# A change to a kernel

A Trainium2 kernel in raw Bass. Each change is traced through the code before it is run; then its result is given, and at the end why.

## The inputs

From the reference program:

~~~python
kernel_name = 'mk_decoder_postln_d1_seqx_r4_0fdf3f'
~~~

The reference program's inputs, by name, type and shape:

~~~text
x: float32 [8, 512, 256]
ctx_512: float32 [8, 1024, 128]
L0_attn_W_qkv: float32 [256, 3072]
L0_attn_RF: float32 [16, 64, 64]
L0_attn_W_out: float32 [1024, 256]
L0_attn_b_out: float32 [256]
L0_xattn_Wk: float32 [256, 256]
L0_xattn_bk: float32 [256]
L0_xattn_Wq: float32 [256, 256]
L0_xattn_bq: float32 [256]
L0_xattn_Wv: float32 [256, 256]
L0_xattn_bv: float32 [256]
L0_xattn_Wck: float32 [128, 256]
L0_xattn_bck: float32 [256]
L0_xattn_Wcq: float32 [256, 256]
L0_xattn_bcq: float32 [256]
L0_xattn_Wcv: float32 [128, 256]
L0_xattn_bcv: float32 [256]
L0_xattn_Wp: float32 [256, 256]
L0_xattn_bp: float32 [256]
L0_ffn_gate_w: float32 [8, 256]
L0_ffn_gate_b: float32 [8]
L0_ffn_w1: float32 [8, 1024, 256]
L0_ffn_b1: float32 [8, 1024]
L0_ffn_w2: float32 [8, 256, 1024]
L0_ffn_b2: float32 [8, 256]
~~~

## The kernel

This version passes the check below. Parts that the changes do not touch are left out, as marked.

~~~python
import numpy as np
import concourse.bass as bass
from concourse import mybir
from contextlib import ExitStack
F32 = mybir.dt.float32
F32R = mybir.dt.float32r
BF16 = mybir.dt.bfloat16
I32 = mybir.dt.int32
U32 = mybir.dt.uint32
ALU = mybir.AluOpType
ACT = mybir.ActivationFunctionType
AX = mybir.AxisListType
P = 128
B, T, C = 8, 512, 256
NT = T // P
KC = C // P
LH, LD = 16, 64
# ... lines 18 to 36 left out
JOBS = [
    ("g0", "A", 0, ("rank",)), ("ksum", "D", 1, ("kf2",)), ("norm", "D", 2, ("gate",)), ("g1", "A", 3, ("kf3",)),
    ("bc0", "D", 0, ("g0",)), ("bc1", "D", 1, ("ksum",)), ("kc0", "B", 2, ("norm",)), ("kv", "A", 3, ("g1",)),
    ("bc2", "D", 0, ("bc0",)), ("bc3", "D", 1, ("bc1",)), ("m0", "A", 2, ("kc0",)), ("m1", "A", 3, ("kv",)),
    ("attn0", "D", 0, ("bc2",)), ("attn1", "D", 1, ("bc3",)), ("vc0", "A", 2, ("m0",)), ("vc1", "A", 3, ("m1",)),
    ("kc1", "B", 0, ("attn0",)), ("x1a", "A", 1, ("attn1",)), ("x1b", "D", 1, ("attn1",)), ("qc0", "B", 2, ("vc0",)), ("q0", "B", 3, ("vc1",)),
    ("k0", "B", 0, ("kc1",)), ("v", "A", 2, ("qc0",)), ("qc1", "A", 3, ("q0",)), ("q1", "A", 3, ("q0",)),
    ("k1", "A", 2, ("v",)), ("qf0", "A", 3, ("qc1", "q1")), ("qf1", "A", 2, ("k1",)),
    ("qf2", "A", 2, ()), ("yT", "A", 3, ()), ("proj0", "D", 0, ()), ("proj1", "D", 0, ()), ("qf3", "A", 1, ()),
    ("kf0", "A", 2, ("qf2",)), ("kf1", "A", 3, ("yT",)), ("x2T", "A", 0, ("proj0", "proj1")), ("gate", "D", 2, ("kf0",)),
    ("kf2", "A", 1, ("qf3",)), ("rank", "D", 0, ("x2T",)), ("kf3", "A", 3, ("kf1",))]
NQF = 4
NJ = len(JOBS)
JN = {name: n for n, (name, _, _, _) in enumerate(JOBS)}
WHO = {name: who for name, who, _, _ in JOBS}
SLOT = {name: slot for name, _, slot, _ in JOBS}
FORMER = {name: former for name, _, _, former in JOBS}
HALF = {"x1a": 0, "x1b": 1, "qc1": 0, "q1": 1, "proj0": 0, "proj1": 1}
ACT_AT = {name: sum(who in "AB" for _, who, _, _ in JOBS[:n + 1]) for name, n in JN.items()}
DVE_AT = {name: sum(who in "DB" for _, who, _, _ in JOBS[:n + 1]) for name, n in JN.items()}
N_ACT, N_DVE = ACT_AT["kf3"], DVE_AT["kf3"]
STAGED = {"kc0": (0, 0, ("qc1", "q1")), "kc1": (1, 0, ("q0", "k1")), "qc0": (0, 0, ("kc0",)), "q0": (1, 0, ("kc1",)),
          "k0": (0, T, ("kc0",)), "qc1": (0, 0, ("qc0",)), "q1": (0, T, ("k0",)), "k1": (1, T, ("kc1",))}
POOL_LOW = ("qc1", "q1", "k1")
LAST_STAGED = ("q0", "qc1", "q1", "k1")
ST = {n: 16 * (2 if n[0] == "q" else 1) for n in STAGED}
HB = 2
PAIRS = XH // HB
# ... lines 65 to 71 left out
NU = NSELF + NTC
E_COLS = [512, 512, 256] + [BANK] * NTC
NMU = 2 * NT + len(MAX_SELF)
MBANKS = 3
# ... lines 76 to 84 left out
FIRST_PARTS = [("k1", 0), ("qf0", 0), ("qf0", 1), ("qf1", 0), ("qf1", 1)]
PARTS = {"qf0": 2, "qf1": 2, "qf2": 2, "qf3": 2, "kf2": 2}
def heads_order():
# ... lines 88 to 100 left out
    for name, part in FIRST_PARTS:
        order += take(3)
        order.append(("part", name, part))
    order += take(MAXES + AHEAD - 3 * len(FIRST_PARTS))
    turns, late = [], []
    steps = PAIRS * NU
    for k in range(0, steps + BEHIND, 2):
# ... lines 108 to 112 left out
        for m in weighed:
            if m % NU == 0 and m and order[-1] == ("keep", m // NU - 1, 0):
                late.append(m)
                continue
# ... lines 117 to 121 left out
        order += [("exp", *divmod(m, NU)) for m in (k, k + 1) if m < steps]
        order += [("weigh", *divmod(m, NU)) for m in late]
        late = []
    assert not maxima
    return order + [("part", "qf2", 0)] + turns + [("part", "qf2", 1)]
ORDER = heads_order()
RING = [e for e in ORDER if e[0] in ("max", "row", "turn")]
# ... lines 129 to 135 left out
assert NTILE % 2 == 1
# ... lines 137 to 142 left out
assert NTILE * TILE >= B * T + E * (TILE - 1) - (TILE - 1)
def decoder(nc, x, xT, ctxT, wqkT, wv_l, rf, w_out, b_out, wk, bk, wq, bq, wv, bv, wck, bck, wcq, bcq,
            wcv, bcv, wp, bp, gate_wT, gate_b, w1T, b1p, w2T, b2, ident_d, mask_qk, mask_kq, sel_d, fold_d,
            tri_d, iota_d, number_d, out, nb=B):
    xs = nc.dram_tensor("xs", [NTILE, TILE, CR], F32, kind="Internal").ap()
    ctx = ExitStack()
    with ctx:
# ... lines 150 to 155 left out
        with nc.sbuf_tensor("w2s", [P, E * NHC * C], F32) as w2s, \
                nc.sbuf_tensor("w1s0", [P, KC, HID], F32) as w1s0, nc.sbuf_tensor("w1s1", [P, KC, HID], F32) as w1s1:
            pass
        w1s = [w1s0, w1s1]
        attentions(nc, x, xT, ctxT, wqkT, wv_l, rf, w_out, b_out, wk, bk, wq, bq, wv, bv, wck, bck,
                   wcq, bcq, wcv, bcv, wp, bp, gate_wT, gate_b, w2T, ident_d, mask_qk, mask_kq, sel_d, fold_d,
                   tri_d, iota_d, number_d, ident, eid, w2s, w1s, b1s, w1T, b1p, s_moved, s_w2, s_w, xs, nb)
        experts(nc, ident, eid, w2s, w1s, b1s, s_moved, s_w2, s_w, xs, w1T, b1p, b2, out)
def attentions(nc, x, xT, ctxT, wqkT, wv_l, rf, w_out, b_out, wk, bk, wq, bq, wv, bv, wck, bck,
               wcq, bcq, wcv, bcv, wp, bp, gate_wT, gate_b, w2T, ident_d, mask_qk, mask_kq, sel_d, fold_d,
               tri_d, iota_d, number_d, ident, eid, w2s, w1s, b1s, w1T, b1p, s_moved, s_w2, s_w, xs, nb):
    scr_k = {name: nc.dram_tensor(f"scr_{name}", [PAIRS, HB, XD, 2, w], F32, kind="Internal").ap()
             for name, w in (("k", T), ("kc", TC_))}
    scr_q = {name: nc.dram_tensor(f"scr_{name}", [PAIRS, HB, XD, 2, 2, T], F32, kind="Internal").ap()
             for name in ("q", "qc")}
    ctx = ExitStack()
    with ctx:
# ... lines 173 to 185 left out
        with nc.sbuf_tensor("den", [P, T], F32) as den, nc.sbuf_tensor("rhi", [P, T], F32R) as rhi, \
                nc.sbuf_tensor("rT", [P, T], F32R) as rT:
            pass
        with nc.sbuf_tensor("whole", [P, len(POOL_LOW), T], F32) as whole:
            pass
        hk.append(sb("hk4", [P, T + TC_], F32R))
        with nc.sbuf_tensor("big_c", [P, 4 * LR], F32) as big_c:
# ... lines 193 to 196 left out
        with nc.sbuf_tensor("big_b", [P, NT * LR], F32) as big_b:
# ... lines 198 to 241 left out
        with nc.sbuf_tensor("x1T", [P, KC, T], F32) as x1T:
# ... lines 243 to 252 left out
        yT_s = g_s[:, :, 0:T]
# ... lines 254 to 295 left out
        s_x = sem("s_x")
        s_ctx = sem("s_ctx")
# ... lines 298 to 301 left out
        s_tile = sem("s_tile")
        s_act = sem("s_act")
# ... lines 304 to 328 left out
        def cur(b, per, k):
            return b * per + (per + k)
# ... lines 331 to 337 left out
        assert NZ * P * BLANKS == NTILE * TILE
        @block.sync
        def _(sp):
# ... lines 341 to 353 left out
            def load_x(b):
                sp.dma_start(x_s[:], x[b].rearrange("(i p) c -> p i c", p=P)).then_inc(s_x, 16)
                sp.dma_start(xT_s[:], xT[b].rearrange("(k p) t -> p k t", p=P)).then_inc(s_x, 16)
            def load_context(b):
                sp.dma_start(ctxT_s[:], ctxT[b]).then_inc(s_ctx, 16)
            load_x(0)
            load_context(0)
# ... lines 361 to 428 left out
                             src.unsqueeze(1).broadcast_to([rows, 2, cols])).then_inc(done, 16)
            def load_queries(name, p, at, done):
                sp.dma_start(hq[p % SLOTS][:, at:at + T].bitcast(F32),
                             scr_q[name][p].rearrange("a r w d t -> (a r w d) t")).then_inc(done, 16)
            def load_cross_keys(p):
                load_keys("kc", p, T, s_cross[p % SLOTS])
            def load_cross_queries(p):
                load_queries("qc", p, T, s_cross[p % SLOTS])
# ... lines 437 to 457 stand in the diff
                stored(b, ("qc0",))
                for p in range(EARLY):
                    load_cross_queries(p)
                stored(b, ("q0", "k0"))
                for p in range(EARLY):
                    load_self(p)
                for n in ("qc1", "q1", "k1"):
                    store(b, n)
                sp.sem_inc(s_pace, 1)
                for p in range(EARLY, PAIRS):
                    if p == PAIRS // 2:
                        stored(b, ("kc1", "qc1", "q1", "k1"))
                    if p >= PAIRS // 2:
                        free_slot(b, p)
# ... lines 472 to 477 stand in the diff
                             w2T[e].rearrange("(k p) c -> p k c", p=P)).then_inc(s_w2, 16)
# ... lines 479 to 486 stand in the diff
            pool.sem_inc(s_xb, 2)
            pool.sem_inc(s_cut, PAIRS * NSELF)
            nc.gpsimd.iota(rowno[:], [[0, 1]], base=0, channel_multiplier=1).then_inc(s_rows, 1)
            pool.wait_ge(s_rows, 1)
            pool.wait_ge(s_const, 16 * LOADS)
            pool.wait_ge(s_setup, 4)
            xs_rows = xs.rearrange("t r c -> (t r) c")
            def first_sum():
                nc.gpsimd.tensor_tensor(psum01, phik[:, 0, :], phik[:, 1, :], ALU.add).then_inc(s_psum, 1)
# ... lines 496 to 502 stand in the diff
                    last = nc.gpsimd.tensor_tensor(xb[:, i, :], x_s[:, i, :], bo_bc[:], ALU.add)
                last.then_inc(s_xb, 1)
                pool.wait_ge(s_tile, cur(b, NJ, JN["attn1"] + 1))
                pool.sem_inc(s_past, 1)
                nc.gpsimd.memset(vca[:, :, :, XD:VW], 1.0).then_inc(s_vone, 1)
                pool.wait_ge(s_ln, cur(b, 2, 1))
                for i in range(NT):
                    last = nc.gpsimd.tensor_tensor(xb[:, i, :], x1[:, i, 0:C], bp_bc[:], ALU.add)
                last.then_inc(s_xb, 1)
                for n, name in enumerate(POOL_LOW):
                    stg, at, _ = STAGED[name]
                    pool.wait_ge(s_act, cur(b, N_ACT, ACT_AT[name]))
                    nc.gpsimd.tensor_tensor(stage[:, stg, 1, at:at + T], whole[:, n, :],
                                            stage[:, stg, 0, at:at + T].bitcast(F32), ALU.subtract).then_inc(s_low, 1)
                for p in range(PAIRS):
                    for n in range(NSELF):
                        k = p * NU + n
                        pool.wait_ge(s_exp, cur(b, NEXP, k + 1))
                        pool.sem_inc(s_past, 1)
                        for j, col in EXP_SELF[n]:
                            block = es[:, k % ERING, :].rearrange("p (a c) -> p a c", a=HB)[:, :, col:col + P]
# ... lines 524 to 531 stand in the diff
                    nc.gpsimd.indirect_dma_start(
                        xs_rows, bass.IndirectOffsetOnAxis(slot[:, i:i + 1], 0), x1[:, i, :], None,
# ... lines 534 to 539 stand in the diff
            pe.sem_inc(s_ring, NRING)
            pe.sem_inc(s_sc, NEXP)
            pe.sem_inc(s_av, NEXP)
            pe.wait_ge(s_rf, 32)
            for q in range(2):
                for n in range(2):
                    pe.wait_ge(s_wqk[2 * q + n], 16)
                    for c in range(2):
                        for j in range(n * WJ, (n + 1) * WJ):
                            last = mm(ps[2 * q + c][:, j * P:(j + 1) * P], wqkT_s[:, q * NPAIR + j, c * P:(c + 1) * P],
                                      rfbd[:, j, :], start=True, stop=True)
                        if n == 1:
                            last.then_inc(s_wprod, 1)
            def ready(b, name, act=None, dve=None, hold=False):
                n = JN[name]
                a = [ACT_AT[f] - (JN[f] > n) * N_ACT for f in FORMER[name] if WHO[f] == "A"]
                d = [DVE_AT[f] - (JN[f] > n) * N_DVE for f in FORMER[name] if WHO[f] != "A"]
                a += [ACT_AT[act]] if act else []
                d += [DVE_AT[dve]] if dve else []
                if a:
                    pe.wait_ge(s_act, cur(b, N_ACT, max(a)))
                if d:
                    pe.wait_ge(s_dve, cur(b, N_DVE, max(d)))
                if hold:
                    pe.sem_inc(s_pace, 1)
                if name in HALF:
                    return ps[SLOT[name]][:, HALF[name] * BANK:(HALF[name] + 1) * BANK]
                return ps[SLOT[name]]
            def job(b, name, fill, act=None, dve=None, hold=False):
                fill(ready(b, name, act, dve, hold)).then_inc(s_tile, 1)
            def part(b, name, n, fill):
                last = fill(ready(b, name) if n == 0 else ps[SLOT[name]], (n,))
                if n == PARTS[name] - 1:
                    last.then_inc(s_tile, 1)
            def ring_slot(b, entry):
                n = RING_AT[entry]
                if n >= MBANKS:
                    kind, p, _ = former = RING[n - MBANKS]
                    if kind == "row":
                        pe.wait_ge(s_mrow, cur(b, PAIRS, p + 1))
                    else:
                        pe.wait_ge(s_red, cur(b, NRED, RED_AT[former]))
# ... lines 582 to 596 left out
                                      start=False, stop=half == 1)
                else:
                    t, half = divmod(n, 2)
                    last = mm(pb, hq[i][at, T + t * P:T + (t + 1) * P],
                              hk[i][at, T + half * BANK:T + (half + 1) * BANK], start=True, stop=True)
                last.then_inc(s_ring, 1)
            def maxima_rows(b, p):
                pb = ring_slot(b, ("row", p, 0))
                pe.wait_ge(s_max, cur(b, PAIRS, p + 1))
                for t in range(NT):
                    last = tr(pb[:, t * P:(t + 1) * P], mpad[:, t, :], ident[:])
                last.then_inc(s_ring, 1)
            def exp_scores(b, p, n):
                i, k = p % SLOTS, p * NU + n
                if n == 0:
                    pe.wait_ge(s_mrow, cur(b, PAIRS, p + 1))
                if k == 0:
                    pe.wait_ge(s_act, cur(b, N_ACT, ACT_AT["qf1"]))
                pe.wait_ge(s_exp, cur(b, NEXP, k - 1))
                pb = [eslot[k % 2][:, a * BANK:(a + 1) * BANK] for a in range(HB)]
                rows = [slice(a * HROW, (a + 1) * HROW) for a in range(HB)]
                w = int(n >= NSELF)
                neg = [minus[at, w:w + 1].broadcast_to([HROW, P]) for at in rows]
                if n < NSELF:
                    for j, col in EXP_SELF[n]:
                        w = T - j * P
                        for a, at in enumerate(rows):
                            mm(pb[a][:, col:col + w], hk[i][at, j * P:(j + 1) * P], hq[i][at, j * P:T],
                               start=True, stop=False)
                        for a, at in enumerate(rows):
                            last = mm(pb[a][:, col:col + w], neg[a], mrow[p % 2][at, j * P:T], start=False, stop=True)
                else:
                    j = n - NSELF
                    for a, at in enumerate(rows):
                        mm(pb[a], hk[i][at, T + j * P:T + (j + 1) * P], hq[i][at, T:2 * T], start=True, stop=False)
                    for a, at in enumerate(rows):
                        last = mm(pb[a], neg[a], mrow[p % 2][at, :], start=False, stop=True)
                last.then_inc(s_sc, 1)
            def weigh(b, p, n):
# ... lines 636 to 645 left out
                for j, col in (EXP_SELF[n] if own else [(n - NSELF, 0)]):
                    first = j if own else 0
                    for f in range(2):
                        tiles = [t for t in (f, f + 2) if t >= first]
                        if not tiles:
                            continue
# ... lines 652 to 668 left out
            def qfeat(i):
                def fill(t, halves=(0, 1)):
                    for a in halves:
                        j = 2 * i + a
                        for c in range(KC):
                            last = mm(t[:, a * T:(a + 1) * T], wqf[:, c, j * P:(j + 1) * P],
                                      xT_s[:, c, :], start=c == 0, stop=c == KC - 1)
                    return last
                return fill
            def kfeat(i):
                def fill(t, halves=(0, 1)):
                    for half in halves:
                        for c in range(KC):
                            last = mm(t[:, half * 512:(half + 1) * 512], xT_s[:, c, i * P:(i + 1) * P],
                                      wkf[:, c, half * 512:(half + 1) * 512], start=c == 0, stop=c == KC - 1)
                    return last
                return fill
            pe.wait_ge(s_x, 32)
            pe.wait_ge(s_setup, 3)
            for n in range(2 * NQF):
                if n >= NQF:
                    pe.wait_ge(s_relu, n - NQF + 1)
                (qfeat(n) if n < NQF else kfeat(n - NQF))(ps[n % NQF]).then_inc(s_early, 1)
            pe.wait_ge(s_const, 16 * LOADS)
            pe.wait_ge(s_setup, 4)
            pe.wait_ge(s_relu, NQF + 1)
            pe.wait_ge(s_fold, 1)
            for c in range(KC):
                last = mm(ps[0][:, 0:C], bv_c[:, 0, c:c + 1].broadcast_to([P, P]), wp_s[:, c, :], start=c == 0, stop=c == KC - 1)
# ... lines 698 to 704 stand in the diff
                            if m == 0 and i == NT - 1:
                                pe.wait_ge(s_act, cur(b, N_ACT, 0))
                            for half in range(2):
                                last = mm(t[:, half * 512:(half + 1) * 512], x_s[:, i, m * P:(m + 1) * P],
                                          phik[:, i, half * 512:(half + 1) * 512], start=i == 0, stop=i == NT - 1)
                        return last
                    return fill
                pe.wait_ge(s_act, cur(b, N_ACT, ACT_AT["kf2"] - N_ACT))
                job(b, "g0", gprod(0))
# ... lines 714 to 718 left out
                job(b, "ksum", fsum)
# ... lines 720 to 725 left out
                job(b, "norm", normprod, dve="ksum")
                job(b, "g1", gprod(1))
# ... lines 728 to 735 left out
                def kcprod(m):
                    def fill(t):
                        for half in range(2):
                            last = mm(t[:, half * 512:(half + 1) * 512], wck_s[:, m * P:(m + 1) * P],
                                      ctxT_s[:, half * 512:(half + 1) * 512], start=True, stop=True)
                        return last
                    return fill
                def mprod(k):
                    def fill(t):
                        for first in range(2):
                            for s in range(2):
                                n = 2 * s + first
                                for a in range(2):
                                    at, j = head_half(4 * k + n, a), 4 * k + n
                                    last = mm(t[a * LD:(a + 1) * LD, n * C:(n + 1) * C], kvh[at, j, :], wo[at, j, :],
                                              start=True, stop=True)
                        return last
                    return fill
                def spread(k):
                    def fill(t):
                        for a in range(2):
                            last = mm(t[:, a * T:(a + 1) * T], sel[:, 2 * k + a, :], rT[:], start=True, stop=True)
                        return last
                    return fill
                job(b, "bc0", spread(0), dve="norm")
                job(b, "bc1", spread(1))
                pe.wait_ge(s_ctx, (b + 1) * 16)
                job(b, "kc0", kcprod(0))
                job(b, "kv", kvprod, act="g1")
                job(b, "bc2", spread(2))
                job(b, "bc3", spread(3))
                job(b, "m0", mprod(0), act="kv", hold=True)
                job(b, "m1", mprod(1), hold=True)
                def attn(half):
                    def fill(t):
                        for k in range(2):
                            if half == 0 and k == 1:
                                pe.wait_ge(s_act, cur(b, N_ACT, ACT_AT["m1"]))
                                pe.wait_ge(s_dve, cur(b, N_DVE, DVE_AT["bc3"]))
                            for a in range(2):
                                i = 2 * half + a
                                for j in range(4 * k, 4 * k + 4):
                                    last = mm(t[:, a * BANK:a * BANK + C], phiq[:, j, i * P:(i + 1) * P], m_s[:, j, :],
                                              start=j == 0, stop=j == NPAIR - 1)
                        return last
                    return fill
                job(b, "attn0", attn(0), act="m0", dve="bc1")
                job(b, "attn1", attn(1))
                def vcprod(k):
                    def fill(t):
                        for a in range(4):
                            last = mm(t[:, a * C:(a + 1) * C], ctxT_s[:, (4 * k + a) * P:(4 * k + a + 1) * P],
                                      wcv_s[:], start=True, stop=True)
                        return last
                    return fill
                job(b, "vc0", vcprod(0))
                job(b, "vc1", vcprod(1))
                job(b, "kc1", kcprod(1))
                def turn(src):
                    def fill(t):
                        for c in range(KC):
                            for i in range(NT):
                                last = tr(t[:, c * T + i * P:c * T + (i + 1) * P], src[:, i, c * P:(c + 1) * P], ident[:])
                        return last
                    return fill
                def turn_half(src, c):
                    def fill(t):
                        for i in range(NT):
                            last = tr(t[:, i * P:(i + 1) * P], src[:, i, c * P:(c + 1) * P], ident[:])
                        return last
                    return fill
                pe.wait_ge(s_ln, cur(b, 2, 1))
                job(b, "x1a", turn_half(x1, 0))
                job(b, "x1b", turn_half(x1, 1))
                def proj(w, m, leads=False):
                    def fill(t):
                        for c in range(KC):
                            if leads and c == 1:
                                pe.wait_ge(s_dve, cur(b, N_DVE, DVE_AT["x1b"]))
                            last = mm(t[:, 0:T], w[:, c, m * P:(m + 1) * P], x1T[:, c, :],
                                      start=c == 0, stop=c == KC - 1)
                        return last
                    return fill
                def rows(src, w, tiles=range(NT)):
                    def fill(t):
                        for n, i in enumerate(tiles):
                            for c in range(KC):
                                last = mm(t[:, n * C:(n + 1) * C], src[:, c, i * P:(i + 1) * P], w[:, c, :],
                                          start=c == 0, stop=c == KC - 1)
                        return last
                    return fill
                job(b, "qc0", proj(wcq_s, 0, True), act="x1a")
                job(b, "q0", proj(wq_s, 0))
                job(b, "k0", proj(wk_s, 0))
                job(b, "v", rows(x1T, wv_s))
                job(b, "qc1", proj(wcq_s, 1))
                job(b, "q1", proj(wq_s, 1))
                pe.wait_ge(s_dve, cur(b, N_DVE, DVE_AT["k0"]))
                for kind, p, n in ORDER:
                    if kind == "max":
                        max_unit(b, p, n)
                    elif kind == "row":
                        maxima_rows(b, p)
                    elif kind == "exp":
                        exp_scores(b, p, n)
                    elif kind == "weigh":
                        weigh(b, p, n)
                    elif kind == "turn":
# ... lines 844 to 849 stand in the diff
                    elif kind == "part":
# ... lines 851 to 865 stand in the diff
                            last = mm(t[:, i * E:(i + 1) * E], x1T[:, c, i * P:(i + 1) * P], gw_s[:, c, :],
# ... lines 867 to 873 stand in the diff
                        mm(t[:, (i + 1) * E:NT * E], ones[:], onehot[:, i].unsqueeze(1).broadcast_to([P, NT - 1 - i, E]),
                           start=False, stop=i == NT - 2)
                    for i in range(NT):
# ... lines 877 to 883 stand in the diff
            act.sem_inc(s_exp, NEXP)
            act.sem_inc(s_keep, PAIRS)
            def relu_q(i, t):
                return nc.scalar.activation(phiq[:, 2 * i:2 * i + 2, :], t[:].rearrange("p (a t) -> p a t", a=2), ACT.Relu)
            def relu_k(i, t):
                return nc.scalar.activation(phik[:, i, :], t[:], ACT.Relu)
            for n in range(2 * NQF):
                act.wait_ge(s_early, n + 1)
# ... lines 892 to 898 stand in the diff
                        return ps[SLOT[name]][:, HALF[name] * BANK:(HALF[name] + 1) * BANK]
                    return ps[SLOT[name]]
                t = full("g0")
                nc.scalar.activation(g_s[:, 0, :], t[:], ACT.Copy).then_inc(s_act, 1)
                def high_part(name, bias_n, m, w, last=True):
                    stg, at, before = STAGED[name]
                    t = full(name)
                    for n in before:
# ... lines 907 to 909 left out
                    if last:
                        high.then_inc(s_act, 1)
                t = full("g1")
                nc.scalar.activation(g_s[:, 1, :], t[:], ACT.Copy).then_inc(s_act, 1)
                high_part("kc0", 1, 0, TC_)
                t = full("kv")
                act.wait_ge(s_setup, 4)
                nc.scalar.activation(kvh[:], t[:, 0:NPAIR * LD].rearrange("p (j r) -> p j r", j=NPAIR),
                                     ACT.Copy).then_inc(s_act, 1)
                for k in range(2):
                    t = full(f"m{k}")
                    nc.scalar.activation(m_s[:, 4 * k:4 * k + 4, :], t[:].rearrange("p (a c) -> p a c", a=4),
                                         ACT.Copy).then_inc(s_act, 1)
                for k in range(2):
                    t = full(f"vc{k}")
                    nc.scalar.activation(vca[:, 4 * k:4 * k + 4, :, 0:XD], t[:].rearrange("p (a h d) -> p a h d", a=4, h=XH),
                                         ACT.Copy).then_inc(s_act, 1)
                high_part("kc1", 1, 1, TC_)
                nc.scalar.activation(x1T[:, 0, :], full("x1a"), ACT.Copy).then_inc(s_act, 1)
# ... lines 929 to 931 left out
                t = full("v")
                nc.scalar.activation(va[:, :, :, 0:XD], t[:].rearrange("p (i h d) -> p i h d", i=NT, h=XH),
                                     ACT.Copy).then_inc(s_act, 1)
                def whole_part(name, bias_n):
                    t = full(name)
                    high_part(name, bias_n, 1, T, last=False)
                    nc.scalar.activation(whole[:, POOL_LOW.index(name), :], t[:, 0:T], ACT.Identity,
                                         bias=bias_c[:, bias_n, 1:2]).then_inc(s_act, 1)
                whole_part("qc1", 3)
                whole_part("q1", 2)
                def maxima_rows(p):
# ... lines 943 to 946 left out
                    nc.scalar.activation(mrow[p % 2][:], mbank[n % MBANKS], ACT.Copy).then_inc(s_mrow, 1)
# ... lines 948 to 954 left out
                def keep(p):
                    act.wait_ge(s_av, cur(b, NEXP, (p + 1) * NU))
                    if p:
                        act.wait_ge(s_ring, cur(b, NRING, RING_AT["turn", p - 1, 0] + 1))
                    nc.scalar.activation(zk[:].rearrange("p w t -> p (w t)"), zbank, ACT.Copy).then_inc(s_keep, 1)
                for kind, p, n in ORDER:
                    if kind == "row":
                        maxima_rows(p)
                    elif kind == "exp":
                        exp_unit(p, n)
                    elif kind == "keep":
# ... lines 966 to 984 stand in the diff
            steps = [0]
            NSTEP = 70
            dve.sem_inc(s_ln, 2)
            dve.sem_inc(s_red, NRED)
            dve.sem_inc(s_max, PAIRS)
            dve.sem_inc(s_ys, PAIRS)
            v.memset(rfbd, 0.0).then_inc(s_zrf, 1)
            v.memset(sel_f, 0.0).then_inc(s_zsel, 1)
# ... lines 993 to 1032 left out
            v.tensor_scalar(lowrow[:], rowin[:], 4.0, -1.0, ALU.is_ge, ALU.mult).then_inc(s_rows, 1)
            dve.wait_ge(s_rows, 3)
            dve.wait_ge(s_early, 2 * NQF + 1)
            v.tensor_tensor(bp_bc[:], ps[0][:, 0:C], bp_bc[:], ALU.add).then_inc(s_fold, 1)
            dve.wait_ge(s_fold, 2)
            dve.sem_inc(s_dve, N_DVE)
            def other_sums(psums):
                v.tensor_tensor(psum23, phik[:, 2, :], phik[:, 3, :], ALU.add).then_inc(s_psum, 1)
                dve.wait_ge(s_psum, psums)
# ... lines 1042 to 1048 stand in the diff
                    dve.wait_ge(s_dstep, b * NSTEP + steps[0])
                def full(name):
                    dve.wait_ge(s_tile, cur(b, NJ, JN[name] + 1))
                    if name in HALF:
                        return ps[SLOT[name]][:, HALF[name] * BANK:(HALF[name] + 1) * BANK]
                    return ps[SLOT[name]]
                t = full("ksum")
                kcols = ksbd[:, 0:2 * (P + 2)].rearrange("p (h w) -> p h w", h=2)
                for a in range(2):
                    for dup in range(2):
                        col, part = 4 * dup + a, slice(a * LD, (a + 1) * LD)
                        last = v.tensor_copy(kcols[part, :, col:col + (NQ - 1) * QUAD + 1:QUAD],
                                             t[part, 0:NPAIR].rearrange("p (h c) -> p h c", h=2))
                last.then_inc(s_dve, 1)
                t = full("norm")
# ... lines 1064 to 1067 left out
                def low_part(name, bias_n, m, w):
                    stg, at, _ = STAGED[name]
                    t = full(name)
                    dve.wait_ge(s_act, cur(b, N_ACT, ACT_AT[name]))
# ... lines 1072 to 1076 left out
                for k in range(4):
                    if k == 2:
                        low_part("kc0", 1, 0, TC_)
                    t = full(f"bc{k}")
                    v.tensor_tensor(phiq[:, 2 * k:2 * k + 2, :], phiq[:, 2 * k:2 * k + 2, :],
                                    t[:].rearrange("p (a t) -> p a t", a=2), ALU.mult).then_inc(s_dve, 1)
                def residual(name, half, apart=C):
                    t = full(name)
# ... lines 1085 to 1101 left out
                v.tensor_copy(x1T[:, 1, :], full("x1b")).then_inc(s_dve, 1)
# ... lines 1103 to 1136 left out
                for kind, p, n in ORDER:
                    if kind == "max":
                        reduce(p, n)
                    elif kind == "turn":
# ... lines 1141 to 1145 left out
                t = full("gate")
# ... lines 1147 to 1154 left out
                t = full("rank")
# ... lines 1156 to 1177 left out
                                     first[:, 0:E].unsqueeze(1).broadcast_to([P, NTILE, E]), ALU.is_ge))
                v.tensor_scalar(known[:], upto[:], used[:, 0:1], None, ALU.is_lt)
                step(v.reduce_sum(newer[:], begun, AX.X))
                step(v.tensor_tensor(owner[:], owner[:], newer[:], ALU.subtract))
                step(v.tensor_tensor(owner[:], owner[:], known[:], ALU.mult))
                step(v.tensor_tensor(owner[:], owner[:], newer[:], ALU.add))
                v.tensor_scalar(eid[:], owner[:], 1.0, None, ALU.subtract).then_inc(s_eid, 1)
                step(v.scalar_tensor_tensor(apart[:], over[:], 0.0, apart[:], ALU.is_le, ALU.mult))
                step(v.tensor_tensor(place[:], apart[:], anew[:], ALU.add))
# ... lines 1187 to 1195 stand in the diff
    step(v.tensor_tensor(mv[:, 2, :], stats[:, :, 1], stats[:, :, 4], ALU.subtract))
    v.tensor_scalar(mv[:, 0, :], mv[:, 0, :], 0.5, None, ALU.mult)
    v.tensor_scalar(mv[:, 1, :], mv[:, 1, :], 1.0 / C, LN_EPS, ALU.mult, ALU.add)
    step(v.scalar_tensor_tensor(mv[:, 3, :], mv[:, 2, :], 0.25, mv[:, 2, :], ALU.mult, ALU.mult))
    ve = nwt[:, 0, :]
    step(v.tensor_tensor(ve, mv[:, 1, :], mv[:, 3, :], ALU.add))
    step(v.tensor_scalar(nwi[:, 0, :], ve.bitcast(I32), 1, None, ALU.logical_shift_right))
    step(v.tensor_scalar(nwi[:, 1, :], nwi[:, 0, :], -1.0, float(0x5F3759DF), ALU.mult, ALU.add))
# ... lines 1204 to 1219 left out
def experts(nc, ident, eid, w2s, w1s, b1s, s_moved, s_w2, s_w, xs, w1T, b1p, b2, out):
    ctx = ExitStack()
    with ctx:
# ... lines 1223 to 1242 left out
        py = [ctx.enter_context(nc.psum_tensor(f"py{i}", [P, TH, 512], F32)) for i in range(2)]
# ... lines 1244 to 1262 left out
        def _(sp):
# ... lines 1264 to 1268 left out
            with sp.Fori(0, NTILE // 2) as tt:
                for i in range(2):
                    following = tt * 2 + (i + 1)
# ... lines 1272 to 1275 left out
                    load_rows(following, 1 - i)
                    sp.wait_ge(s_ha, tt * (2 * NH2) + (2 + i) * NH2)
                    sp.sem_inc(s_pace, 1)
                    load_weights(sp, eid, w1s, b1s, w1T, b1p, s_w, following, 1 - i)
# ... lines 1280 to 1283 left out
        def _(pool):
# ... lines 1285 to 1311 left out
            with pool.Fori(0, NTILE // 2 - 1) as tt:
# ... lines 1313 to 1322 left out
        def _(pe):
# ... lines 1324 to 1358 left out
            with pe.Fori(0, NTILE // 2) as tt:
# ... lines 1360 to 1363 left out
        def _(act):
            act.sem_inc(s_ha, 2 * NH2)
            def copy_turned(i):
                nc.scalar.activation(xinT[i][:], px[:, 0:KC * TILE].rearrange("p (k t) -> p k t", k=KC), ACT.Copy).then_inc(s_xc, 1)
# ... lines 1368 to 1380 left out
            with act.Fori(0, NTILE // 2) as tt:
# ... lines 1382 to 1385 left out
        def _(dve):
            v = nc.vector
            steps = [0]
            dve.sem_inc(s_yr, 2)
            def tile(tt, i):
                def tile_step(ins):
                    steps[0] += 1
                    ins.then_inc(s_step, 1)
                    dve.wait_ge(s_step, tt * E_STEPS + steps[0])
# ... lines 1395 to 1404 left out
            with dve.Fori(0, NTILE // 2) as tt:
                for i in range(2):
                    tile(tt, i)
            assert steps[0] == E_STEPS, steps[0]
            steps[0] = 0
# ... lines 1410 to 1412 left out
def kernel(**inputs):
# ... lines 1414 to 1445 left out
    for name in _ORDER:
        arrays[f"in_{name}"] = c(a[name])
        args.append(nc.dram_tensor(f"in_{name}", a[name].shape, mybir.dt.from_np(a[name].dtype), kind="ExternalInput").ap())
    args.append(nc.dram_tensor("out_0", (B, T, C), F32, kind="ExternalOutput").ap())
# ... lines 1450 to 1452 left out
~~~

## The check

Each version is built for the chip and then run in the instruction-level simulator with its race detector on. The run must end, and the outputs must be finite and agree with the reference within bounds. A version can fail by a data race, a semaphore race, a deadlock, NaN or inf, wrong values, a read of memory that it has not written, or a refusal by the build. The simulator fills memory that was never written with NaN and refuses most reads of bytes that still belong to an earlier tile. The race detector takes semaphore waits and drains, with what follows from them, as order. Queue order serves between TensorE's matmuls and transposes, except in the row-tile case below; on another engine it does not order a compute instruction's write after an earlier compute instruction's read, whatever the distance. It also counts as data races, when nothing orders them, two engines on one PSUM bank and 32-partition quadrant, reads included; two matmuls from different row tiles of one tiling mode into one bank and quadrant; and two Pool instructions in which different Q7 cores both read or both write the same 16 partitions, the cores being counted from each operand's start partition. A wait on an engine's compute instruction covers its earlier compute instructions. Most reads of SBUF or PSUM bytes last written under another tensor's name are refused, padding included.

## Change 1, to the kernel above

~~~diff
--- before.py
+++ after.py
@@ -437,21 +437,23 @@
             def load_self(p):
                 load_queries("q", p, 0, s_self[p % SLOTS])
                 load_keys("k", p, 0, s_self[p % SLOTS])
-            with sp.Fori(0, nb) as b:
-                following = sp.snap((b + 1) % nb)
+            def batch(b, final):
+                following = None if final else sp.snap(b + 1)
                 store(b, "kc0")
                 sp.wait_ge(s_xb, cur(b, 2, 1))
                 sp.sem_inc(s_pace, 1)
                 sp.wait_ge(s_tile, cur(b, NJ, JN["g1"] + 1))
                 sp.sem_inc(s_pace, 1)
-                load_x(following)
+                if not final:
+                    load_x(following)
                 stored(b, ("kc0",))
                 for p in range(PAIRS // 2):
                     load_cross_keys(p)
                 store(b, "kc1")
                 sp.wait_ge(s_tile, cur(b, NJ, JN["kc1"] + 1))
                 sp.sem_inc(s_pace, 1)
-                load_context(following)
+                if not final:
+                    load_context(following)
                 for n in ("qc0", "q0", "k0"):
                     store(b, n)
                 sp.sem_inc(s_pace, 1)
@@ -472,6 +474,9 @@
                         load_cross_keys(p)
                     load_cross_queries(p)
                     load_self(p)
+            with sp.Fori(0, nb - 1) as b:
+                batch(b, False)
+            batch(nb - 1, True)
             sp.wait_ge(s_av, NEXP * (nb + 1))
             for e in range(E):
                 sp.dma_start(w2s[:, e * NHC * C:(e + 1) * NHC * C].rearrange("p (k c) -> p k c", k=NHC),
@@ -479,8 +484,8 @@
             sp.wait_ge(s_dve, N_DVE * (nb + 1))
             sp.wait_ge(s_eid, nb)
             load_weights(sp, eid, w1s, b1s, w1T, b1p, s_w, 0, 0)
-            sp.wait_ge(s_x, (nb + 1) * 32)
-            sp.wait_ge(s_ctx, (nb + 1) * 16)
+            sp.wait_ge(s_x, nb * 32)
+            sp.wait_ge(s_ctx, nb * 16)
             sp.wait_ge(s_blank, 16 * NZ)
         @block.gpsimd
         def _(pool):
@@ -496,7 +501,7 @@
             pool.wait_ge(s_fold, 2)
             pool.wait_ge(s_relu, 2 * NQF)
             first_sum()
-            with pool.Fori(0, nb) as b:
+            def batch(b, final):
                 pool.wait_ge(s_x, (b + 1) * 32)
                 pool.wait_ge(s_dve, cur(b, N_DVE, DVE_AT["proj1"] - N_DVE))
                 for i in range(NT):
@@ -524,8 +529,9 @@
                             last = nc.gpsimd.affine_select(block, block, [[0, HB], [1, P]], ALU.is_ge, 0.0, base=0,
                                                            channel_multiplier=-1)
                         last.then_inc(s_cut, 1)
-                pool.wait_ge(s_act, cur(b, N_ACT, ACT_AT["kf1"]))
-                first_sum()
+                if not final:
+                    pool.wait_ge(s_act, cur(b, N_ACT, ACT_AT["kf1"]))
+                    first_sum()
                 pool.wait_ge(s_route, b + 1)
                 pool.sem_inc(s_past, 1)
                 for i in range(NT):
@@ -534,6 +540,9 @@
                         bounds_check=NTILE * TILE - 1).then_inc(s_moved, 16)
                 pool.wait_ge(s_moved, (b + 1) * (NT * 16))
                 pool.sem_inc(s_sent, 1)
+            with pool.Fori(0, nb - 1) as b:
+                batch(b, False)
+            batch(nb - 1, True)
         @block.tensor
         def _(pe):
             mm, tr = nc.tensor.matmul, nc.tensor.transpose
@@ -698,7 +707,7 @@
             last.then_inc(s_early, 1)
             pe.wait_ge(s_early, 2 * NQF + 1)
             pe.sem_inc(s_tile, NJ)
-            with pe.Fori(0, nb) as b:
+            def batch(b, final):
                 def gprod(m):
                     def fill(t):
                         for i in range(NT):
@@ -844,6 +853,10 @@
                         turn_results(b, p)
                     elif p == "k1":
                         job(b, p, proj(wk_s, 1))
+                    elif final and n == 0:
+                        pe.sem_inc(s_tile, 1)
+                    elif final:
+                        continue
                     elif p == "qf0" and n == 0:
                         pe.wait_ge(s_x, (b + 2) * 32)
                         part(b, p, n, qfeat(0))
@@ -851,15 +864,26 @@
                         part(b, p, n, qfeat(int(p[-1])))
                 pe.wait_ge(s_ys, cur(b, PAIRS, PAIRS))
                 job(b, "yT", turn(y_s))
-                part(b, "qf3", 0, qfeat(3))
+                if not final:
+                    part(b, "qf3", 0, qfeat(3))
                 job(b, "proj0", rows(yT_s, wp_s, (0, 1)), act="yT")
                 job(b, "proj1", rows(yT_s, wp_s, (2, 3)))
-                part(b, "qf3", 1, qfeat(3))
-                job(b, "kf0", kfeat(0))
-                job(b, "kf1", kfeat(1))
+                if final:
+                    pe.sem_inc(s_tile, 1)
+                else:
+                    part(b, "qf3", 1, qfeat(3))
+                if final:
+                    pe.sem_inc(s_tile, 1)
+                else:
+                    job(b, "kf0", kfeat(0))
+                if final:
+                    pe.sem_inc(s_tile, 1)
+                else:
+                    job(b, "kf1", kfeat(1))
                 pe.wait_ge(s_ln, cur(b, 2, 2))
                 job(b, "x2T", turn(x1))
-                part(b, "kf2", 0, kfeat(2))
+                if not final:
+                    part(b, "kf2", 0, kfeat(2))
                 def gate(t):
                     for i in range(NT):
                         for c in range(KC):
@@ -867,7 +891,10 @@
                                       start=c == 0, stop=c == KC - 1)
                     return last
                 job(b, "gate", gate, act="x2T")
-                part(b, "kf2", 1, kfeat(2))
+                if final:
+                    pe.sem_inc(s_tile, 1)
+                else:
+                    part(b, "kf2", 1, kfeat(2))
                 def rank(t):
                     mm(t[:, 0:NT * E], tri[:], onehot[:].rearrange("p i e -> p (i e)"), start=True, stop=False)
                     for i in range(NT - 1):
@@ -877,7 +904,13 @@
                         last = mm(t[:, NT * E:(NT + 1) * E], ones[:], onehot[:, i], start=i == 0, stop=i == NT - 1)
                     return last
                 job(b, "rank", rank, dve="gate")
-                job(b, "kf3", kfeat(3))
+                if final:
+                    pe.sem_inc(s_tile, 1)
+                else:
+                    job(b, "kf3", kfeat(3))
+            with pe.Fori(0, nb - 1) as b:
+                batch(b, False)
+            batch(nb - 1, True)
         @block.scalar
         def _(act):
             act.sem_inc(s_mrow, PAIRS)
@@ -892,7 +925,7 @@
                 (relu_q(n, ps[n]) if n < NQF else relu_k(n - NQF, ps[n - NQF])).then_inc(s_relu, 1)
             act.wait_ge(s_relu, 2 * NQF)
             act.sem_inc(s_act, N_ACT)
-            with act.Fori(0, nb) as b:
+            def batch(b, final):
                 def full(name):
                     act.wait_ge(s_tile, cur(b, NJ, JN[name] + 1))
                     if name in HALF:
@@ -966,19 +999,33 @@
                         keep(p)
                     elif p == "k1":
                         whole_part("k1", 0)
+                    elif kind == "part" and n == 1 and final:
+                        act.sem_inc(s_act, 1)
                     elif kind == "part" and n == 1:
                         relu_q(int(p[-1]), full(p)).then_inc(s_act, 1)
                 t = full("yT")
                 nc.scalar.activation(yT_s, t[:].rearrange("p (c t) -> p c t", c=KC), ACT.Copy).then_inc(s_act, 1)
-                relu_q(3, full("qf3")).then_inc(s_act, 1)
+                if final:
+                    act.sem_inc(s_act, 1)
+                else:
+                    relu_q(3, full("qf3")).then_inc(s_act, 1)
                 for n in LAST_STAGED:
                     act.wait_ge(s_st[n], cur(b, ST[n], ST[n]))
                 for i in range(2):
-                    relu_k(i, full(f"kf{i}")).then_inc(s_act, 1)
+                    if final:
+                        act.sem_inc(s_act, 1)
+                    else:
+                        relu_k(i, full(f"kf{i}")).then_inc(s_act, 1)
                 t = full("x2T")
                 nc.scalar.activation(x1T[:], t[:].rearrange("p (c t) -> p c t", c=KC), ACT.Copy).then_inc(s_act, 1)
                 for i in range(2, NT):
-                    relu_k(i, full(f"kf{i}")).then_inc(s_act, 1)
+                    if final:
+                        act.sem_inc(s_act, 1)
+                    else:
+                        relu_k(i, full(f"kf{i}")).then_inc(s_act, 1)
+            with act.Fori(0, nb - 1) as b:
+                batch(b, False)
+            batch(nb - 1, True)
         @block.vector
         def _(dve):
             v = nc.vector
@@ -1042,7 +1089,8 @@
                 v.tensor_tensor(psum01, psum01, psum23, ALU.add).then_inc(s_psum, 1)
             dve.wait_ge(s_relu, 2 * NQF)
             other_sums(2)
-            with dve.Fori(0, nb) as b:
+            def batch(b, final):
+                steps[0] = 0
                 def step(ins):
                     steps[0] += 1
                     ins.then_inc(s_dstep, 1)
@@ -1187,9 +1235,13 @@
                 v.scalar_tensor_tensor(room[:], fresh[:], float(TILE), over[:], ALU.mult, ALU.subtract)
                 v.tensor_copy(used[:], first[:, E:E + 1])
                 step(v.tensor_tensor(place[:], place[:], total, ALU.add))
-                dve.wait_ge(s_act, cur(b, N_ACT, N_ACT))
-                other_sums(cur(b, 3, 2))
-            assert steps[0] == NSTEP, steps[0]
+                if not final:
+                    dve.wait_ge(s_act, cur(b, N_ACT, N_ACT))
+                    other_sums(cur(b, 3, 2))
+                assert steps[0] == NSTEP, steps[0]
+            with dve.Fori(0, nb - 1) as b:
+                batch(b, False)
+            batch(nb - 1, True)
 def layer_norm_steps(v, step, src, dst, stats, mv, nwt, nwi, done, n=NT):
     even, odd = stats[:, :, 1:3], stats[:, :, 4:6]
     v.tensor_tensor(mv[:, 0:2, :].rearrange("p w i -> p i w"), even, odd, ALU.add)
~~~

### Trace

1. The hunks in order.
 - SP: the loop body becomes `batch(b, final)`, run by `Fori(0, nb - 1)` and then once more with `b = nb - 1`. The final run drops `load_x` and `load_context`. The closing waits on `s_x` and `s_ctx` become `nb * 32` and `nb * 16`.
 - Pool: same split. The final run drops the wait on `kf1` and `first_sum()`, touching `s_psum`, `psum01` and `phik`.
 - PE: same split. The final run drops the qf0 to qf3 and kf0 to kf3 matmuls (PSUM slots 1, 2, 3) and puts `pe.sem_inc(s_tile, 1)` in their places.
 - ACT: same split. The final run drops the `relu_q` and `relu_k` evictions with their `full(...)` waits and puts `act.sem_inc(s_act, 1)` in their places.
 - DVE: same split. `steps[0] = 0` opens each body, the assert moves inside, and the final run drops the wait on `N_ACT` and `other_sums`.

2. Do the load counts agree? Before the loop one `load_x` gives 32 on `s_x`. Trips 0 to 6 add 7 × 32, so the total is 256 = `nb * 32`. `s_ctx` reaches 8 × 16 = 128 = `nb * 16`. Pool in batch 7 waits for `(b + 1) * 32` = 256, which is reached. The PE wait `(b + 2) * 32` for qf0 would ask for 288 in batch 7, but `elif final and n == 0` and `elif final: continue` stand before that branch. `sp.snap(b + 1)` is at most 7, inside `x`. No hang comes from the loads.

3. Does DVE's step count hold? `step` waits for `b * NSTEP + steps[0]`, and the reset makes the second traced body start from 0 with `b` = 7, so its first wait is 491, right after the 490 of seven batches. `other_sums` is used only outside the final body, and what the dropped sums feed is batch b + 1. This bookkeeping closes.

4. Do the increments sum to NJ and N_ACT? On PE the final run replaces qf0, qf1 and qf2 (each at n == 0), qf3, kf0, kf1, kf2 and kf3: eight jobs, eight `sem_inc`s. The `k1` entry has its own earlier branch and still runs. On ACT qf0, qf1 and qf2 come at n == 1, followed by qf3 and four kf: eight again. The places follow JOBS order: k1, qf0, qf1, qf2, yT, proj0, proj1, qf3, kf0, kf1, x2T, gate, kf2, rank, kf3. Totals are right, so no wait starves by count.

5. What does each increment stand for? Real jobs use `fill(...).then_inc(s_tile, 1)` or an activation's `.then_inc(s_act, 1)`, both attached to the producing instruction. The replacements are bare `sem_inc`s. The Trainium skill on PSUM says that semaphore ops belong to the sequencer, which waits only until prior instructions are dispatched, so such an increment can fire while the engine still works. The question is whether any new `sem_inc` follows an unfinished instruction that adds to the same semaphore.

6. ACT around yT, batch 7. The lines in order are `nc.scalar.activation(yT_s, ...).then_inc(s_act, 1)`, then at once `act.sem_inc(s_act, 1)` for qf3. The old `full("qf3")` wait is gone. Call the count before the copy n − 1, so that `ACT_AT["yT"]` = n and `ACT_AT["qf3"]` = n + 1. PE's `job(b, "proj0", rows(yT_s, ...), act="yT")` waits for n. With the copy still running, the qf3 increment makes the count n. The wait passes and PE reads `yT_s` while ACT writes it. Does something between order the two? No line does; the next waits, on `s_st[n]` for LAST_STAGED, come after that increment. Two different increments can meet the one wait.

7. ACT around x2T. The x2T copy into `x1T` carries `.then_inc(s_act, 1)`, and two bare increments for kf2 and kf3 follow with no wait. PE's `job(b, "gate", gate, act="x2T")` wants `ACT_AT["x2T"]`; the kf2 bare increment can supply it. The gate would then read old `x1T` columns. This is the same fault again.

8. PE around proj0 and proj1. After `job(b, "proj1", ...)` three bare increments on `s_tile` follow (qf3, kf0, kf1), before `pe.wait_ge(s_ln, cur(b, 2, 2))`. DVE's consumer of proj0 uses `full`, that is `s_tile >= JN["proj0"] + 1`, then proj1 the next value. With both matmul groups in flight, the bare increments already give both values. DVE would read the bank PE is still writing, which is a PSUM conflict besides. Likewise the kf2 increment follows the gate matmuls directly, and `full("gate")` on DVE can be met by it.

9. The earliest place in batch 7. In ORDER, `take(3)` comes before k1 and another `take(3)` between k1 and the qf0 entry. On PE the ring waits of units 3, 4 and 5 concern units 0, 1 and 2 (MBANKS = 3), all issued before k1. So they do not prove k1 complete, and the qf0 `sem_inc(s_tile, 1)` can meet ACT's `full("k1")`. On ACT, `whole_part("k1", 0)` ends with an activation on `s_act`, and the qf0 and qf1 `sem_inc`s follow. What `maxima_rows` waits for in lines 943 to 946 is left out, but a row is not shown to lie between. Pool's wait for `ACT_AT["k1"]` before it reads `whole[:, 2, :]` can then be met by the qf0 increment.

10. Is the wait for `ACT_AT["qf1"]` at `k == 0` in `exp_scores` also weak? It needs every earlier increment on `s_act`, k1's included, and the next bare one, qf2, comes at the end of ORDER, after the exps that themselves need this PE work. So that count is complete when met, and the slots drained by qc1, q1 and k1 are safe there.

11. Were bare increments harmless in the kernel before? `pe.sem_inc(s_tile, NJ)` follows `pe.wait_ge(s_early, 2 * NQF + 1)`, and `act.sem_inc(s_act, N_ACT)` follows the wait on `s_relu`. No tile or eviction job with an increment on those semaphores was outstanding. That condition is what the final body loses.

12. Weighing. Shapes, space and counts hold, and the first seven batches follow the old body. The final batch mixes sequencer increments with completion increments on `s_tile` and `s_act`, where waits sit at intermediate values. Those waits (k1, yT, proj0, proj1, gate, x2T) can be satisfied by the wrong increment on any schedule the detector considers. A data race on `yT_s`, `x1T` or a PSUM bank is the consequence, ranked second, with wrong values after it. The forecast is a semaphore race in the last batch, first around k1 and qf0.

Verdict before the run: it fails with a semaphore race (chance of passing: 13 in 100).

### Result

The version failed with a semaphore race.

~~~text
SemaphoreRace: Activation (I-5953) waits for semaphore $122 s_tile >= 346, which can be met by PE (I-3594) (incremented it to 346) and also by PE (I-3601) (incremented it to 347): on hardware the wait may pass after either.
~~~

## Trying a fix

Step 9 found this: with `NJ` = 40, 346 is ACT's `full("k1")` in batch 7, and `qf0`'s bare increment makes 347. The faults of steps 6 to 8 are mended too. PE's new branch also counts `keep` entries, against step 4, so it needs `kind == "part"`.

~~~diff
--- before.py
+++ after.py
@@ -708,4 +708,7 @@
             pe.wait_ge(s_early, 2 * NQF + 1)
             pe.sem_inc(s_tile, NJ)
+            def skip(b, name):
+                pe.wait_ge(s_tile, cur(b, NJ, JN[name]))
+                pe.sem_inc(s_tile, 1)
             def batch(b, final):
                 def gprod(m):
@@ -854,6 +857,6 @@
                     elif p == "k1":
                         job(b, p, proj(wk_s, 1))
-                    elif final and n == 0:
-                        pe.sem_inc(s_tile, 1)
+                    elif final and kind == "part" and n == 0:
+                        skip(b, p)
                     elif final:
                         continue
@@ -870,13 +873,13 @@
                 job(b, "proj1", rows(yT_s, wp_s, (2, 3)))
                 if final:
-                    pe.sem_inc(s_tile, 1)
+                    skip(b, "qf3")
                 else:
                     part(b, "qf3", 1, qfeat(3))
                 if final:
-                    pe.sem_inc(s_tile, 1)
+                    skip(b, "kf0")
                 else:
                     job(b, "kf0", kfeat(0))
                 if final:
-                    pe.sem_inc(s_tile, 1)
+                    skip(b, "kf1")
                 else:
                     job(b, "kf1", kfeat(1))
@@ -893,5 +896,5 @@
                 job(b, "gate", gate, act="x2T")
                 if final:
-                    pe.sem_inc(s_tile, 1)
+                    skip(b, "kf2")
                 else:
                     part(b, "kf2", 1, kfeat(2))
@@ -906,5 +909,5 @@
                 job(b, "rank", rank, dve="gate")
                 if final:
-                    pe.sem_inc(s_tile, 1)
+                    skip(b, "kf3")
                 else:
                     job(b, "kf3", kfeat(3))
@@ -926,4 +929,7 @@
             act.wait_ge(s_relu, 2 * NQF)
             act.sem_inc(s_act, N_ACT)
+            def skip(b, name):
+                act.wait_ge(s_act, cur(b, N_ACT, ACT_AT[name] - 1))
+                act.sem_inc(s_act, 1)
             def batch(b, final):
                 def full(name):
@@ -1001,5 +1007,5 @@
                         whole_part("k1", 0)
                     elif kind == "part" and n == 1 and final:
-                        act.sem_inc(s_act, 1)
+                        skip(b, p)
                     elif kind == "part" and n == 1:
                         relu_q(int(p[-1]), full(p)).then_inc(s_act, 1)
@@ -1007,5 +1013,5 @@
                 nc.scalar.activation(yT_s, t[:].rearrange("p (c t) -> p c t", c=KC), ACT.Copy).then_inc(s_act, 1)
                 if final:
-                    act.sem_inc(s_act, 1)
+                    skip(b, "qf3")
                 else:
                     relu_q(3, full("qf3")).then_inc(s_act, 1)
@@ -1014,5 +1020,5 @@
                 for i in range(2):
                     if final:
-                        act.sem_inc(s_act, 1)
+                        skip(b, f"kf{i}")
                     else:
                         relu_k(i, full(f"kf{i}")).then_inc(s_act, 1)
@@ -1021,5 +1027,5 @@
                 for i in range(2, NT):
                     if final:
-                        act.sem_inc(s_act, 1)
+                        skip(b, f"kf{i}")
                     else:
                         relu_k(i, full(f"kf{i}")).then_inc(s_act, 1)
~~~

Each `skip` waits for exactly the increments its own engine placed earlier, so a bare increment comes after every one that another engine's wait counts. With `keep` excluded, PE's final total is `NJ` again. Each wait needs only earlier work of the same engine, so it should add no cycle. The remaining risk is an order that the dropped waits or matmul jobs gave by the way; the later `x2T` and `qf1` waits appear to cover the printed reuses. Chance of passing: 86 in 100.

The patched version passed the check.

The run confirms the whole patch; no run tested the `keep` hunk, or the other hunks, alone, and the patched version was not run on a chip. It cures the fault and keeps the shortened last batch. It gives up some queueing ahead: PE and ACT wait out their own work. "Every bare increment needs its engine's own count first" is too wide: PE's `kf0` and `kf1` follow `qf3`'s bare increment, which is already ordered.

## Why change 1 failed

The deciding rule is in the Trainium skill on PSUM: a sequencer increment waits only for dispatch of earlier instructions, while an engine-attached one fires on completion. Before the change the increments in these places hung on real matmuls and activations.

The printed code holds a second fault, which no message reported. `ORDER` also has entries such as `("keep", m // NU - 1, 0)`, for which PE has no branch of its own. The old body let them fall past `elif kind == "part":` without effect. In the final body `elif final and n == 0` came first and added an increment on `s_tile` for each. A branch that adds an increment for skipped entries, placed before a test of the kind, must add it only for those entries, or surplus counts can meet later waits before their jobs are issued.

A chip could be harmed by the first fault: ACT could read the k1 slot while PE writes it, a bank collision by the same skill. Chip behaviour is not run.

The trace in hindsight. Steps 5 and 9 decided it: step 5 gave the dispatch rule, and step 9 named the pair on PE that the run reported. The loads of step 2 (256) and the step count of step 3 (491) recount correctly.

Step 4 miscounted PE. Eight jobs were replaced, but `elif final and n == 0` also took the `keep` entries, so the final batch gave `s_tile` more than `NJ`. Step 12's statement that counts hold falls with it. The ACT side does add eight, since its branch tests `kind == "part"`.

Step 9 rested partly on left-out lines: the body of `take` and ACT's `maxima_rows`. The result settles the PE half of step 9. The ACT and Pool pairs of steps 6, 7 and 9 and the later PE pairs of step 8 were not reported, so the first run does not settle them; in the patched version each of those bare increments comes after a wait on its own engine's count.

To carry over. When skipped work is replaced by bare semaphore increments to keep counts, check whether an earlier instruction on that engine still owes a completion increment to the same semaphore and a wait sits at that value. A wait for the engine's own count before the bare increment keeps the order. Check also that the branch that adds the increment catches only the skipped entries.
